# A change to a kernel

A Trainium2 kernel in raw Bass. Each change is traced through the code before it is run; then its result is given, and at the end why.

## The inputs

From the reference program:

~~~python
kernel_name = 'mk_dlrm_tower_d1_rec_r8_e3bb91'
~~~

The reference program's inputs, by name, type and shape:

~~~text
r_bottom_output: float32 [2048, 128]
ids: int32 [2048, 26]
tbl_0: float32 [125000, 128]
tbl_1: float32 [12500, 128]
tbl_2: float32 [12500, 128]
tbl_3: float32 [1000, 128]
tbl_4: float32 [1000, 128]
tbl_5: float32 [12500, 128]
tbl_6: float32 [1250, 128]
tbl_7: float32 [12500, 128]
tbl_8: float32 [12500, 128]
tbl_9: float32 [1000, 128]
tbl_10: float32 [1250, 128]
tbl_11: float32 [12500, 128]
tbl_12: float32 [12500, 128]
tbl_13: float32 [1000, 128]
tbl_14: float32 [1000, 128]
tbl_15: float32 [12500, 128]
tbl_16: float32 [1250, 128]
tbl_17: float32 [1000, 128]
tbl_18: float32 [1250, 128]
tbl_19: float32 [12500, 128]
tbl_20: float32 [1000, 128]
tbl_21: float32 [1000, 128]
tbl_22: float32 [1000, 128]
tbl_23: float32 [1000, 128]
tbl_24: float32 [1000, 128]
tbl_25: float32 [1000, 128]
W_top1: float32 [479, 512]
b_top1: float32 [512]
W_top2: float32 [512, 256]
b_top2: float32 [256]
W_top3: float32 [256, 1]
~~~

## The kernel

This version passes the check below.

~~~python
from contextlib import ExitStack
import concourse.bass as bass
from concourse import mybir
P = 128
D = 128
BATCH = 2048
TABLES = 26
SLOTS = TABLES + 1
BLOCK_TILES = 4
BLOCKS = BATCH // (P * BLOCK_TILES)
TILES = BLOCKS * BLOCK_TILES
BLOCK = P * BLOCK_TILES
HIDDEN1, HIDDEN2 = 512, 256
M1, M2 = HIDDEN1 // P, HIDDEN2 // P
ONEHOT = [3, 4, 9, 13, 14, 17, 20, 21]
ONEHOT_ROWS = 1000
CHUNKS = 8
ACT_CHUNK = 5
ROW_PARTS = ONEHOT_ROWS // CHUNKS
NH = len(ONEHOT)
GATHERED = [f for f in range(TABLES) if f not in ONEHOT]
NG = len(GATHERED)
SLOT_TABLES = GATHERED + ONEHOT
GROUP = 4
GROUPS = -(-NG // GROUP)
SIZES = [min(GROUP, NG - GROUP * g) for g in range(GROUPS)]
BLOCK_GROUPS = BLOCK_TILES * GROUPS
RING = 2
QUADRANT = 32
GRAM = SLOTS - 1
TABLE_RING = 4
COLUMNS_FROM = [15, 19, 23, 11]
PAIR_TILES = 4
COLUMN_ROWS = [c + PAIR_TILES - 1 for c in COLUMNS_FROM]
ASIDE = 10
ASIDE_MOVES = [(7, 4, 10), (3, 4, 6), (1, 2, 2)]
FREE_ROW = QUADRANT * 3 + COLUMN_ROWS[3]
assert FREE_ROW + sum(n for _, _, n in ASIDE_MOVES) == P
K1 = PAIR_TILES + 1
F32 = mybir.dt.float32
F32R = mybir.dt.float32r
I32 = mybir.dt.int32
ALU = mybir.AluOpType
ACT = mybir.ActivationFunctionType
def dlrm_tower(nc, xT, ids, onehot_ids, row_numbers, gathered, onehot_tables, w1, b1, w2, b2, w3, out):
    with ExitStack() as ctx:
        def sb(name, shape, dt=F32):
            return ctx.enter_context(nc.sbuf_tensor(name, shape, dt))
        def psum(name, shape):
            return ctx.enter_context(nc.psum_tensor(name, shape, F32))
        def sem(name):
            return ctx.enter_context(nc.semaphore(name))
        identity = sb("identity", [P, P])
        index = [sb(f"index{h}", [P, 2 * NG], I32) for h in range(2)]
        rows = sb("rows", [P, RING, NG, D])
        features = sb("features", [P, BLOCK_TILES, P, SLOTS])
        bottom = sb("bottom", [P, BLOCK])
        bottom_hi = sb("bottom_hi", [P, BLOCK], F32R)
        bottom_lo = sb("bottom_lo", [P, BLOCK], F32R)
        row_number = sb("row_number", [P, CHUNKS + 2])
        distance = sb("distance", [P, BLOCK])
        table_raw = sb("table_raw", [P, 2, CHUNKS, D])
        table_hi = sb("table_hi", [P, TABLE_RING, CHUNKS, D], F32R)
        table_lo = sb("table_lo", [P, TABLE_RING, CHUNKS, D], F32R)
        wanted = sb("wanted", [P, 2, BLOCK], I32)
        pairs = sb("pairs", [P, 2, PAIR_TILES, P])
        aside = sb("aside", [P, 2, ASIDE, P])
        pairs_hi = sb("pairs_hi", [P, PAIR_TILES, BLOCK], F32R)
        pairs_lo = sb("pairs_lo", [P, PAIR_TILES, BLOCK], F32R)
        w1_hi = sb("w1_hi", [P, K1, HIDDEN1], F32R)
        w1_lo = sb("w1_lo", [P, K1, HIDDEN1], F32R)
        w2_hi = sb("w2_hi", [P, M1, HIDDEN2], F32R)
        w2_lo = sb("w2_lo", [P, M1, HIDDEN2], F32R)
        b1_sb = sb("b1_sb", [P, M1])
        b2_sb = sb("b2_sb", [P, M2])
        w3_sb = sb("w3_sb", [P, M2])
        h1 = sb("h1", [P, 2, BLOCK])
        y_sb = sb("y_sb", [1, BLOCK])
        onehot = sb("onehot", [P, CHUNKS, BLOCK], F32R)
        h1_hi = onehot[:, 0:M1]
        h1_lo = onehot[:, M1:2 * M1]
        h2 = aside[:, 1].rearrange("p c n -> p (c n)")[:, 0:M2 * BLOCK].rearrange("p (m n) -> p m n", m=M2)
        w1_raw = aside[:].rearrange("p r c n -> p (r c n)").rearrange("p (k n) -> p k n", k=K1)
        w2_raw = h1[:].rearrange("p r n -> p (r n)").rearrange("p (k n) -> p k n", k=M1)
        turned = psum("turned", [P, 2, GROUP, P])
        gram = psum("gram", [P, 2, P // 4, QUADRANT])
        acc = psum("acc", [P, 2, BLOCK])
        index_landed = [sem(f"index_landed{h}") for h in range(2)]
        rows_landed = [[sem(f"rows_landed{r}_{g}") for g in range(GROUPS)] for r in range(RING)]
        bottom_landed = sem("bottom_landed")
        raw_landed = [sem(f"raw_landed{r}") for r in range(2)]
        wanted_landed = [sem(f"wanted_landed{r}") for r in range(2)]
        w1_landed = sem("w1_landed")
        w2_landed = sem("w2_landed")
        small_landed = sem("small_landed")
        row_number_landed = sem("row_number_landed")
        aside_landed = [sem(f"aside_landed{r}") for r in range(2)]
        out_landed = sem("out_landed")
        identity_zero = sem("identity_zero")
        identity_ready = sem("identity_ready")
        transposed = sem("transposed")
        grammed = sem("grammed")
        onehot_used = sem("onehot_used")
        accumulated = sem("accumulated")
        turned_out = sem("turned_out")
        act_regrouped = sem("act_regrouped")
        acc_out = sem("acc_out")
        table_high = sem("table_high")
        distance_ready = sem("distance_ready")
        act_chunk_ready = sem("act_chunk_ready")
        weights_high = sem("weights_high")
        dve_regrouped = sem("dve_regrouped")
        table_split = sem("table_split")
        onehot_ready = sem("onehot_ready")
        weights_split = sem("weights_split")
        cleared = sem("cleared")
        slot0_ready = sem("slot0_ready")
        bottom_high = sem("bottom_high")
        bottom_split = sem("bottom_split")
        pairs_high = sem("pairs_high")
        pairs_split = sem("pairs_split")
        h1_high = sem("h1_high")
        h1_split = sem("h1_split")
        gate = {name: sem(f"gate_{name}") for name in ("sp", "pool", "act")}
        PRIME_TRANSPOSED = RING * GROUPS
        PRIME_TURNED = 2
        PRIME_GRAMMED = BLOCK_TILES
        PRIME_REGROUPED = 2
        PRIME_PAIRS = 2
        PRIME_H1 = 2
        PRIME_OUT = 16
        MLP_FILLS = M1 + M2 + 1
        ALL = slice(0, BLOCK)
        LAST_PASSES = (slice(0, BLOCK - P), slice(BLOCK - P, BLOCK))
        ACT_QUADRANTS = (2, 3, 3, 3)
        def fills_before(b):
            return b * (NH + MLP_FILLS) + NH
        def fills_before_round(r):
            return 0 if isinstance(r, int) and r == 0 else fills_before(r - 1)
        def at_least(eng, semaphore, count):
            if not (isinstance(count, int) and count <= 0):
                eng.wait_ge(semaphore, count)
        def gated(eng, name, semaphore, count):
            at_least(eng, semaphore, count)
            if not isinstance(count, int):
                eng.sem_inc(gate[name], 1)
        block = ctx.enter_context(nc.Block())
        @block.sync
        def _(sp):
            def load_raw(r, i):
                at_least(sp, table_split, r * NH + (i - 1 if i >= 2 else 0))
                sp.dma_start(table_raw[0:ROW_PARTS, i % 2], onehot_tables[i].rearrange("(p c) d -> p c d", c=CHUNKS)
                             ).then_inc(raw_landed[i % 2], 16)
            def load_wanted(r, i):
                used = r * NH + (i - 1 if i >= 2 else 0)
                gated(sp, "sp", onehot_ready, used * (CHUNKS - 1))
                gated(sp, "sp", act_chunk_ready, used)
                sp.dma_start(wanted[:, i % 2, :], onehot_ids[i:i + 1, bass.ds(r * BLOCK, BLOCK)].to_broadcast([P, BLOCK])
                             ).then_inc(wanted_landed[i % 2], 16)
            def load_bottom(b):
                gated(sp, "sp", bottom_split, b)
                sp.dma_start(bottom[:], xT[:, bass.ds(b * BLOCK, BLOCK)]).then_inc(bottom_landed, 16)
            def load_index(b, h):
                for r in range(RING):
                    for g in range(GROUPS):
                        gated(sp, "sp", rows_landed[r][g], 16 * SIZES[g] * (2 * (b - 1) + h + 1))
                sp.dma_start(index[h][:], ids[bass.ds(b, 1), h].rearrange("o p i -> (o p) i")).then_inc(
                    index_landed[h], 16)
            def move_aside(b, q):
                sp.wait_ge(act_regrouped, b * BLOCK_TILES + q + 1 + PRIME_REGROUPED)
                sp.wait_ge(dve_regrouped, b * BLOCK_TILES + q + 1 + PRIME_REGROUPED)
                row = FREE_ROW
                for c, columns, n in ASIDE_MOVES:
                    sp.dma_start(pairs[row:row + n, q % 2, 0:columns, :],
                                 aside[0:n, q % 2, c - 1:c - 1 + columns, :]).then_inc(aside_landed[q % 2], 16)
                    row += n
            sp.dma_start(index[0][:], ids[0, 0]).then_inc(index_landed[0], 16)
            load_wanted(0, 0)
            sp.dma_start(row_number[:], row_numbers).then_inc(row_number_landed, 16)
            load_raw(0, 1)
            load_wanted(0, 1)
            sp.dma_start(index[1][:], ids[0, 1]).then_inc(index_landed[1], 16)
            for i in range(2, NH):
                load_raw(0, i)
                load_wanted(0, i)
                if i == 2:
                    load_bottom(0)
            sp.dma_start(w1_raw, w1).then_inc(w1_landed, 16)
            sp.dma_start(w2_raw, w2).then_inc(w2_landed, 16)
            for to, of in ((b1_sb, b1), (b2_sb, b2), (w3_sb, w3)):
                sp.dma_start(to[:], of).then_inc(small_landed, 16)
            with sp.Fori(0, BLOCKS - 1) as b:
                for i in range(2):
                    load_raw(b + 1, i)
                    load_wanted(b + 1, i)
                load_index(b + 1, 0)
                load_bottom(b + 1)
                move_aside(b, 0)
                move_aside(b, 1)
                load_raw(b + 1, 2)
                move_aside(b, 2)
                load_raw(b + 1, 3)
                move_aside(b, 3)
                load_index(b + 1, 1)
                for i in range(2, NH):
                    load_wanted(b + 1, i)
                    if i + 2 < NH:
                        load_raw(b + 1, i + 2)
            for q in range(BLOCK_TILES):
                move_aside(BLOCKS - 1, q)
            sp.wait_ge(out_landed, 16 * (BLOCKS + 1) + PRIME_OUT)
        @block.gpsimd
        def _(pool):
            pool.memset(identity[:], 0.0).then_inc(identity_zero, 1)
            pool.wait_ge(identity_zero, 1)
            pool.affine_select(out=identity[:], in_=identity[:], compare_op=ALU.not_equal, fill=1.0,
                               base=0, pattern=[[-1, P]], channel_multiplier=1).then_inc(identity_ready, 1)
            with pool.Fori(0, BLOCKS) as b:
                for q in range(BLOCK_TILES):
                    if q % 2 == 0:
                        pool.wait_ge(index_landed[q // 2], b * 16 + 16)
                    for g in range(GROUPS):
                        if g == 0:
                            gated(pool, "pool", transposed, b * BLOCK_GROUPS + q * GROUPS + 2)
                        if g == 2:
                            gated(pool, "pool", transposed, b * BLOCK_GROUPS + (q + 1) * GROUPS)
                        for f in range(GROUP * g, GROUP * g + SIZES[g]):
                            at = (q % 2) * NG + f
                            pool.indirect_dma_start(
                                out=rows[:, q % RING, f, :], out_offset=None, in_=gathered[f],
                                in_offset=bass.IndirectOffsetOnAxis(ap=index[q // 2][:, at:at + 1], axis=0),
                            ).then_inc(rows_landed[q % RING][g], 16)
        TURN_SAMPLES = 16
        TURN_TABLE = NH - GROUPS - 1
        TURN_STEPS = (1, 3)
        @block.tensor
        def _(pe):
            pe.sem_inc(transposed, PRIME_TRANSPOSED)
            pe.sem_inc(grammed, PRIME_GRAMMED)
            def transpose_group(b, q, g):
                n = q * GROUPS + g
                pe.wait_ge(rows_landed[q % RING][g], 16 * SIZES[g] * (2 * b + q // 2 + 1))
                pe.wait_ge(turned_out, b * BLOCK_GROUPS + n - 1 + PRIME_TURNED)
                for i in range(SIZES[g]):
                    last = pe.transpose(turned[:, n % 2, i, :], rows[:, q % RING, GROUP * g + i, :], identity[:])
                last.then_inc(transposed, 1)
            def onehot_lookups(r, turn=None):
                for i in range(NH):
                    base = fills_before_round(r)
                    at_least(pe, acc_out, base if i == 0 else base + i - 1)
                    at_least(pe, table_split, r * NH + i + 1)
                    for c in range(CHUNKS):
                        if c != ACT_CHUNK:
                            pe.wait_ge(onehot_ready, (r * NH + i) * (CHUNKS - 1) + c + (1 if c < ACT_CHUNK else 0))
                        else:
                            pe.wait_ge(act_chunk_ready, r * NH + i + 1)
                        pe.matmul(acc[:, i % 2, :], table_hi[0:ROW_PARTS, i % TABLE_RING, c, :], onehot[0:ROW_PARTS, c, :],
                                  start=(c == 0), stop=False)
                        last = pe.matmul(acc[:, i % 2, :], table_lo[0:ROW_PARTS, i % TABLE_RING, c, :],
                                         onehot[0:ROW_PARTS, c, :], start=False, stop=(c == CHUNKS - 1))
                        if c < CHUNKS - 1:
                            last.then_inc(onehot_used, 1)
                        if turn and c == CHUNKS // 2 and 0 <= i - TURN_TABLE < GROUPS:
                            turn(i - TURN_TABLE)
                    last.then_inc(accumulated, 1)
            def gram_tile(b, q, turn=None):
                pe.wait_ge(turned_out, b * BLOCK_GROUPS + (q + 1) * GROUPS + PRIME_TURNED)
                pe.wait_ge(act_regrouped, b * BLOCK_TILES + q - 1 + PRIME_REGROUPED)
                pe.wait_ge(dve_regrouped, b * BLOCK_TILES + q - 1 + PRIME_REGROUPED)
                for i in range(P):
                    at = QUADRANT * (i % 4)
                    last = pe.matmul(gram[at:at + GRAM, q % 2, i // 4, 0:GRAM],
                                     features[:, q, i, 0:GRAM], features[:, q, i, 1:SLOTS], start=True, stop=True)
                    if turn and (i + 1) % TURN_SAMPLES == 0 and (i + 1) // TURN_SAMPLES <= GROUPS:
                        turn((i + 1) // TURN_SAMPLES - 1)
                last.then_inc(grammed, 1)
            def product(to, w_hi, w_lo, x_hi, x_lo, first, last):
                pe.matmul(to, w_hi, x_hi, start=first, stop=False)
                pe.matmul(to, w_hi, x_lo, start=False, stop=False)
                return pe.matmul(to, w_lo, x_hi, start=False, stop=last)
            def mlp(b, samples, fill, base, turn=None):
                first_pass = samples.start == 0
                tiles = samples.stop // P
                h1_before = b * M1 + (0 if first_pass else M1) + PRIME_H1
                pe.wait_ge(bottom_split, b + 1)
                for m in range(M1):
                    pe.wait_ge(acc_out, base + max(fill - 1, 0))
                    to = acc[:, fill % 2, samples]
                    at = slice(m * P, (m + 1) * P)
                    for step, k in enumerate((PAIR_TILES, *range(PAIR_TILES))):
                        if k == 0 and m == 0:
                            pe.wait_ge(pairs_split, b * BLOCK_TILES + tiles + PRIME_PAIRS)
                        x_hi, x_lo = ((bottom_hi[:, samples], bottom_lo[:, samples]) if k == PAIR_TILES
                                      else (pairs_hi[:, k, samples], pairs_lo[:, k, samples]))
                        last = product(to, w1_hi[:, k, at], w1_lo[:, k, at], x_hi, x_lo,
                                       k == PAIR_TILES, k == PAIR_TILES - 1)
                        if turn and step in TURN_STEPS and m * len(TURN_STEPS) + TURN_STEPS.index(step) < GROUPS:
                            turn(m * len(TURN_STEPS) + TURN_STEPS.index(step))
                    last.then_inc(accumulated, 1)
                    fill += 1
                pe.wait_ge(acc_out, base + fill)
                at = [slice(m * P, (m + 1) * P) for m in range(M2)]
                for k, m in [(k, m) for ks in (range(M1 - 1), (M1 - 1,)) for m in range(M2) for k in ks]:
                    if m == 0:
                        pe.wait_ge(h1_split, h1_before + k + 1)
                    last = product(acc[:, (fill + m) % 2, samples], w2_hi[:, k, at[m]], w2_lo[:, k, at[m]],
                                   h1_hi[:, k, samples], h1_lo[:, k, samples], k == 0, k == M1 - 1)
                    if k == M1 - 1:
                        last.then_inc(accumulated, 1)
                fill += M2
            def output_layer(samples, fill, base):
                pe.wait_ge(acc_out, base + fill)
                for k in range(M2):
                    last = pe.matmul(acc[0:1, fill % 2, samples], w3_sb[:, k:k + 1], h2[:, k, samples],
                                     start=(k == 0), stop=(k == M2 - 1))
                last.then_inc(accumulated, 1)
            def first_gram(b, after_group1=None):
                def between(g):
                    transpose_group(b, 2, g)
                    if g == 1 and after_group1:
                        after_group1()
                pe.wait_ge(slot0_ready, b + 1)
                gram_tile(b, 0, between)
            def block_steps(b, more):
                if more:
                    gram_tile(b, 1, lambda g: transpose_group(b, 3, g))
                    gram_tile(b, 2)
                    gram_tile(b, 3)
                    onehot_lookups(b + 1, lambda g: transpose_group(b, BLOCK_TILES, g))
                    mlp(b, ALL, NH, fills_before(b), lambda g: transpose_group(b, BLOCK_TILES + 1, g))
                    first_gram(b + 1, lambda: output_layer(ALL, NH + MLP_FILLS - 1, fills_before(b)))
                else:
                    gram_tile(b, 1)
                    gram_tile(b, 2)
                    mlp(b, LAST_PASSES[0], 0, fills_before(b))
                    output_layer(LAST_PASSES[0], MLP_FILLS - 1, fills_before(b))
                    for g in range(GROUPS):
                        transpose_group(b, 3, g)
                    gram_tile(b, 3)
                    mlp(b, LAST_PASSES[1], MLP_FILLS, fills_before(b))
                    output_layer(LAST_PASSES[1], 2 * MLP_FILLS - 1, fills_before(b))
            onehot_lookups(0)
            pe.wait_ge(identity_ready, 1)
            for q in range(2):
                for g in range(GROUPS):
                    transpose_group(0, q, g)
            pe.wait_ge(acc_out, NH)
            pe.wait_ge(cleared, 1)
            pe.wait_ge(weights_split, 2)
            first_gram(0)
            with pe.Fori(0, BLOCKS - 1) as b:
                block_steps(b, True)
            block_steps(BLOCKS - 1, False)
        def regroup(copy, q, quadrants):
            for s in quadrants:
                def of(n, c, columns):
                    return gram[QUADRANT * s:QUADRANT * s + n, q % 2, :, c - 1:c - 1 + columns].rearrange(
                        "f t k -> f k t")
                def to(t, start, n, columns):
                    return t[start:start + n, q % 2, 0:columns, :].rearrange("f k (t s) -> f s k t", s=4)[:, s]
                copy(to(aside, 0, ASIDE, ASIDE), of(ASIDE, 1, ASIDE))
                for j in range(4):
                    last = copy(to(pairs, QUADRANT * j, COLUMN_ROWS[j], PAIR_TILES),
                                of(COLUMN_ROWS[j], COLUMNS_FROM[j], PAIR_TILES))
            return last
        @block.scalar
        def _(act):
            act.sem_inc(turned_out, PRIME_TURNED)
            act.sem_inc(act_regrouped, PRIME_REGROUPED)
            act.sem_inc(out_landed, PRIME_OUT)
            def turned_group(b, q, g):
                if g == 0:
                    act.wait_ge(grammed, b * BLOCK_TILES + q + 1 - BLOCK_TILES + PRIME_GRAMMED)
                n = q * GROUPS + g
                act.wait_ge(transposed, b * BLOCK_GROUPS + n + 1 + PRIME_TRANSPOSED)
                at = 1 + GROUP * g
                nc.scalar.copy(features[:, q % BLOCK_TILES, :, at:at + SIZES[g]].rearrange("d b f -> d f b"),
                               turned[:, n % 2, 0:SIZES[g], :]).then_inc(turned_out, 1)
            def turned_tile(b, q):
                for g in range(GROUPS):
                    turned_group(b, q, g)
            def regroup_tile(b, q):
                act.wait_ge(grammed, b * BLOCK_TILES + q + 1 + PRIME_GRAMMED)
                act.wait_ge(pairs_split, b * BLOCK_TILES + q - 1 + PRIME_PAIRS)
                regroup(nc.scalar.copy, q, range(ACT_QUADRANTS[q])).then_inc(act_regrouped, 1)
            def table_high_part(r, i):
                uses = (NH + 1 - i % 2) // 2
                act.wait_ge(raw_landed[i % 2], 16 * (r * uses + i // 2 + 1))
                if i >= TABLE_RING:
                    act.wait_ge(accumulated, fills_before_round(r) + i + 1 - TABLE_RING)
                nc.scalar.copy(table_hi[0:ROW_PARTS, i % TABLE_RING], table_raw[0:ROW_PARTS, i % 2]).then_inc(
                    table_high, 1)
            def act_chunk(r, i):
                act.wait_ge(wanted_landed[i % 2], 16 * (r * ((NH + 1 - i % 2) // 2) + i // 2 + 1))
                at_least(act, act_chunk_ready, r * NH + i)
                nc.scalar.activation(distance[0:ROW_PARTS, :], wanted[0:ROW_PARTS, i % 2, :], ACT.Abs,
                                     bias=row_number[0:ROW_PARTS, CHUNKS:CHUNKS + 1]).then_inc(distance_ready, 1)
                act.wait_ge(distance_ready, r * NH + i + 1)
                if i >= 1:
                    act.wait_ge(onehot_used, (r * NH + i - 1) * (CHUNKS - 1) + ACT_CHUNK + 1)
                nc.scalar.activation(onehot[0:ROW_PARTS, ACT_CHUNK, :], distance[0:ROW_PARTS, :], ACT.Relu, scale=-1.0,
                                     bias=row_number[0:ROW_PARTS, CHUNKS + 1:CHUNKS + 2]).then_inc(act_chunk_ready, 1)
            def onehot_out(r, turned_of=None):
                for i in range(NH):
                    if turned_of and 0 <= i - TURN_TABLE < GROUPS:
                        turned_of(i - TURN_TABLE)
                    if i + 1 < NH:
                        act_chunk(r, i + 1)
                    act.wait_ge(accumulated, fills_before_round(r) + i + 1)
                    nc.scalar.copy(features[:, :, :, 1 + NG + i].rearrange("d q b -> d (q b)"),
                                   acc[:, i % 2, :]).then_inc(acc_out, 1)
                    if i + TABLE_RING < NH:
                        table_high_part(r, i + TABLE_RING)
            def mlp_out(b, samples, fill, base, turned_of=None):
                h1_before = b * M1 + (0 if samples.start == 0 else M1) + PRIME_H1
                for m in range(M1):
                    if turned_of:
                        for g in range(m * len(TURN_STEPS), min((m + 1) * len(TURN_STEPS), GROUPS)):
                            turned_of(g)
                    act.wait_ge(accumulated, base + fill + 1)
                    act.wait_ge(h1_split, h1_before + m - 1)
                    nc.scalar.activation(h1[:, m % 2, samples], acc[:, fill % 2, samples], ACT.Relu,
                                         bias=b1_sb[:, m:m + 1]).then_inc(acc_out, 1)
                    fill += 1
                for m in range(M2):
                    act.wait_ge(accumulated, base + fill + 1)
                    nc.scalar.activation(h2[:, m, samples], acc[:, fill % 2, samples], ACT.Relu,
                                         bias=b2_sb[:, m:m + 1]).then_inc(acc_out, 1)
                    fill += 1
            def output(b, samples, fill, base):
                act.wait_ge(accumulated, base + fill + 1)
                act.wait_ge(out_landed, 16 * b + PRIME_OUT)
                nc.scalar.copy(y_sb[:, samples], acc[0:1, fill % 2, samples]).then_inc(acc_out, 1)
                gated(act, "act", acc_out, base + fill + 1)
                act.dma_start(out[:, bass.ds(b * BLOCK + samples.start, samples.stop - samples.start)],
                              y_sb[:, samples]).then_inc(out_landed, 16)
            def block_steps(b, more):
                for q in range(BLOCK_TILES):
                    if q == 3 and not more:
                        mlp_out(b, LAST_PASSES[0], 0, fills_before(b))
                        output(b, LAST_PASSES[0], MLP_FILLS - 1, fills_before(b))
                        turned_tile(b, 3)
                    regroup_tile(b, q)
                    if more:
                        if q == 0:
                            turned_tile(b, 3)
                        if q == 1:
                            act_chunk(b + 1, 0)
                        table_high_part(b + 1, q)
                if more:
                    onehot_out(b + 1, lambda g: turned_group(b, BLOCK_TILES, g))
                    mlp_out(b, ALL, NH, fills_before(b), lambda g: turned_group(b, BLOCK_TILES + 1, g))
                    for g in range(GROUPS):
                        turned_group(b + 1, 2, g)
                        if g == 1:
                            output(b, ALL, NH + MLP_FILLS - 1, fills_before(b))
                else:
                    mlp_out(b, LAST_PASSES[1], MLP_FILLS, fills_before(b))
                    output(b, LAST_PASSES[1], 2 * MLP_FILLS - 1, fills_before(b))
            act.dma_start(table_raw[0:ROW_PARTS, 0], onehot_tables[0].rearrange("(p c) d -> p c d", c=CHUNKS)
                          ).then_inc(raw_landed[0], 16)
            table_high_part(0, 0)
            act.wait_ge(row_number_landed, 16)
            act_chunk(0, 0)
            for i in range(1, TABLE_RING):
                table_high_part(0, i)
            onehot_out(0)
            turned_tile(0, 0)
            act.wait_ge(w1_landed, 16)
            nc.scalar.copy(w1_hi[:], w1_raw).then_inc(weights_high, 1)
            act.wait_ge(w2_landed, 16)
            nc.scalar.copy(w2_hi[:], w2_raw).then_inc(weights_high, 1)
            turned_tile(0, 1)
            act.wait_ge(small_landed, 3 * 16)
            act.wait_ge(cleared, 1)
            act.wait_ge(weights_split, 2)
            turned_tile(0, 2)
            with act.Fori(0, BLOCKS - 1) as b:
                block_steps(b, True)
            block_steps(BLOCKS - 1, False)
        @block.vector
        def _(dve):
            dve.sem_inc(dve_regrouped, PRIME_REGROUPED)
            dve.sem_inc(pairs_split, PRIME_PAIRS)
            dve.sem_inc(h1_split, PRIME_H1)
            def table_low_part(r, i):
                dve.wait_ge(table_high, r * NH + i + 1)
                dve.tensor_tensor(table_lo[0:ROW_PARTS, i % TABLE_RING], table_raw[0:ROW_PARTS, i % 2],
                                  table_hi[0:ROW_PARTS, i % TABLE_RING], ALU.subtract).then_inc(table_split, 1)
            def onehot_chunk(r, i, c):
                if c == ACT_CHUNK:
                    return
                if c == 0:
                    uses = (NH + 1 - i % 2) // 2
                    dve.wait_ge(wanted_landed[i % 2], 16 * (r * uses + i // 2 + 1))
                if i >= 1:
                    if c < CHUNKS - 1:
                        dve.wait_ge(onehot_used, (r * NH + i - 1) * (CHUNKS - 1) + c + 1)
                    else:
                        dve.wait_ge(accumulated, fills_before_round(r) + i)
                dve.tensor_scalar(onehot[0:ROW_PARTS, c, :], wanted[0:ROW_PARTS, i % 2, :],
                                  row_number[0:ROW_PARTS, c:c + 1], None, ALU.is_equal).then_inc(onehot_ready, 1)
            def onehots(r, i):
                if i >= TABLE_RING:
                    table_low_part(r, i)
                for c in range(CHUNKS):
                    onehot_chunk(r, i, c)
            def fill_slot0(b):
                dve.wait_ge(bottom_landed, 16 * (b + 1))
                dve.tensor_copy(features[:, :, :, 0].rearrange("d q b -> d (q b)"), bottom[:]).then_inc(slot0_ready, 1)
            def split_bottom(b):
                dve.tensor_copy(bottom_hi[:], bottom[:]).then_inc(bottom_high, 1)
                dve.wait_ge(bottom_high, b + 1)
                dve.tensor_tensor(bottom_lo[:], bottom[:], bottom_hi[:], ALU.subtract).then_inc(bottom_split, 1)
            def regroup_tile(b, q):
                dve.wait_ge(grammed, b * BLOCK_TILES + q + 1 + PRIME_GRAMMED)
                dve.wait_ge(pairs_split, b * BLOCK_TILES + q - 1 + PRIME_PAIRS)
                regroup(dve.tensor_copy, q, range(ACT_QUADRANTS[q], 4)).then_inc(dve_regrouped, 1)
            def split_tile(b, q):
                dve.wait_ge(act_regrouped, b * BLOCK_TILES + q + 1 + PRIME_REGROUPED)
                dve.wait_ge(dve_regrouped, b * BLOCK_TILES + q + 1 + PRIME_REGROUPED)
                dve.wait_ge(aside_landed[q % 2], 16 * len(ASIDE_MOVES) * (2 * b + q // 2 + 1))
                at = slice(q * P, (q + 1) * P)
                dve.tensor_copy(pairs_hi[:, :, at], pairs[:, q % 2]).then_inc(pairs_high, 1)
                dve.wait_ge(pairs_high, b * BLOCK_TILES + q + 1)
                dve.tensor_tensor(pairs_lo[:, :, at], pairs[:, q % 2], pairs_hi[:, :, at],
                                  ALU.subtract).then_inc(pairs_split, 1)
            def split_h1(b, samples, base, done):
                for m in range(M1):
                    dve.wait_ge(acc_out, base + m + 1)
                    dve.tensor_copy(h1_hi[:, m, samples], h1[:, m % 2, samples]).then_inc(h1_high, 1)
                    dve.wait_ge(h1_high, b * M1 + done + m + 1)
                    dve.tensor_tensor(h1_lo[:, m, samples], h1[:, m % 2, samples], h1_hi[:, m, samples],
                                      ALU.subtract).then_inc(h1_split, 1)
            def block_steps(b, more):
                for q in range(BLOCK_TILES):
                    regroup_tile(b, q)
                    if more:
                        for c in range(3 * q, min(3 * q + 3, CHUNKS)):
                            onehot_chunk(b + 1, 0, c)
                    if 0 < q < 3:
                        split_tile(b, q - 1)
                    if more and q in LOW_PARTS:
                        for i in LOW_PARTS[q]:
                            table_low_part(b + 1, i)
                    if not more and q == 2:
                        split_tile(b, 2)
                        split_h1(b, LAST_PASSES[0], fills_before(b), 0)
                if more:
                    for i in range(1, NH):
                        onehots(b + 1, i)
                        if i == 1:
                            for k in range(LOW_AHEAD, TABLE_RING):
                                table_low_part(b + 1, k)
                        if i in SPLIT_AFTER:
                            split_tile(b, SPLIT_AFTER[i])
                    split_h1(b, ALL, fills_before(b) + NH, 0)
                    fill_slot0(b + 1)
                    split_bottom(b + 1)
                else:
                    split_tile(b, 3)
                    split_h1(b, LAST_PASSES[1], fills_before(b) + MLP_FILLS, M1)
            LOW_PARTS = {1: (0,), 2: (1, 2)}
            LOW_AHEAD = 3
            SPLIT_AFTER = {2: 2, 4: 3}
            dve.memset(pairs[:], 0.0).then_inc(cleared, 1)
            dve.wait_ge(row_number_landed, 16)
            onehots(0, 0)
            for i in range(TABLE_RING):
                table_low_part(0, i)
                if i:
                    onehots(0, i)
            for i in range(TABLE_RING, NH):
                onehots(0, i)
            fill_slot0(0)
            split_bottom(0)
            dve.wait_ge(weights_high, 2)
            dve.tensor_tensor(w1_lo[:], w1_raw, w1_hi[:], ALU.subtract).then_inc(weights_split, 1)
            dve.tensor_tensor(w2_lo[:], w2_raw, w2_hi[:], ALU.subtract).then_inc(weights_split, 1)
            dve.wait_ge(weights_split, 2)
            dve.wait_ge(cleared, 1)
            with dve.Fori(0, BLOCKS - 1) as b:
                block_steps(b, True)
            block_steps(BLOCKS - 1, False)
def layer1_rows():
    import numpy as np
    feature = [0] + [1 + t for t in SLOT_TABLES]
    number = {}
    for f in range(SLOTS):
        for g in range(f + 1, SLOTS):
            number[f, g] = number[g, f] = len(number) // 2
    at = np.full((P, PAIR_TILES), -1)
    for k in range(PAIR_TILES):
        for j in range(4):
            g = COLUMNS_FROM[j] + k
            for f in range(g):
                at[QUADRANT * j + f, k] = number[feature[f], feature[g]]
        row = FREE_ROW
        for c, columns, n in ASIDE_MOVES:
            if k < columns:
                for f in range(c + k):
                    at[row + f, k] = number[feature[f], feature[c + k]]
            row += n
    return at, len(number) // 2
def kernel(**inputs):
    import numpy as np
    import concourse.bacc as bacc
    from concourse.bass_utils import run_bass_kernel_spmd
    a = {name: np.asarray(v) for name, v in inputs.items()}
    at, pairs = layer1_rows()
    w1 = np.zeros((P, K1, HIDDEN1), np.float32)
    w1[:, :PAIR_TILES][at >= 0] = a["W_top1"][at[at >= 0]]
    w1[:, PAIR_TILES] = a["W_top1"][pairs:]
    row_numbers = np.arange(P * CHUNKS, dtype=np.float32).reshape(P, CHUNKS)
    row_numbers = np.concatenate([row_numbers, -row_numbers[:, ACT_CHUNK:ACT_CHUNK + 1], np.ones((P, 1), np.float32)], axis=1)
    arrays = {
        "in_xT": a["r_bottom_output"].T,
        "in_ids": a["ids"][:, GATHERED].reshape(BLOCKS, 2, 2, P, NG).transpose(0, 1, 3, 2, 4).reshape(BLOCKS, 2, P, 2 * NG),
        "in_onehot_ids": a["ids"][:, ONEHOT].T,
        "in_row_numbers": row_numbers,
        "in_w1": w1,
        "in_b1": a["b_top1"].reshape(M1, P).T,
        "in_w2": a["W_top2"].reshape(M1, P, HIDDEN2).transpose(1, 0, 2),
        "in_b2": a["b_top2"].reshape(M2, P).T,
        "in_w3": a["W_top3"].reshape(M2, P).T,
    }
    for f in range(TABLES):
        arrays[f"in_tbl_{f}"] = a[f"tbl_{f}"]
    arrays = {name: np.ascontiguousarray(x) for name, x in arrays.items()}
    nc = bacc.Bacc("TRN2", target_bir_lowering=False, num_devices=1)
    ap = {name: nc.dram_tensor(name, x.shape, mybir.dt.from_np(x.dtype), kind="ExternalInput").ap()
          for name, x in arrays.items()}
    out = nc.dram_tensor("out", (BATCH, 1), F32, kind="ExternalOutput").ap()
    dlrm_tower(nc, ap["in_xT"], ap["in_ids"], ap["in_onehot_ids"], ap["in_row_numbers"],
               [ap[f"in_tbl_{f}"] for f in GATHERED], [ap[f"in_tbl_{f}"] for f in ONEHOT],
               ap["in_w1"], ap["in_b1"], ap["in_w2"], ap["in_b2"], ap["in_w3"],
               out.rearrange("n o -> o n"))
    r = run_bass_kernel_spmd(nc, [arrays], core_ids=[0])
    return r.results[0]["out"]
~~~

## The check

Each version is built for the chip and then run in the instruction-level simulator with its race detector on. The run must end, and the outputs must be finite and agree with the reference within bounds. A version can fail by a data race, a semaphore race, a deadlock, NaN or inf, wrong values, a read of memory that it has not written, or a refusal by the build. The simulator fills memory that was never written with NaN and refuses most reads of bytes that still belong to an earlier tile. The race detector takes semaphore waits and drains, with what follows from them, as order. Queue order serves between TensorE's matmuls and transposes, except in the row-tile case below; on another engine it does not order a compute instruction's write after an earlier compute instruction's read, whatever the distance. It also counts as data races, when nothing orders them, two engines on one PSUM bank and 32-partition quadrant, reads included; two matmuls from different row tiles of one tiling mode into one bank and quadrant; and two Pool instructions in which different Q7 cores both read or both write the same 16 partitions, the cores being counted from each operand's start partition. A wait on an engine's compute instruction covers its earlier compute instructions. Most reads of SBUF or PSUM bytes last written under another tensor's name are refused, padding included.

## Change 1, to the kernel above

~~~diff
--- before.py
+++ after.py
@@ -29,6 +29,7 @@
 QUADRANT = 32
 GRAM = SLOTS - 1
 TABLE_RING = 4
+TABLES_AHEAD = TABLE_RING - 1
 COLUMNS_FROM = [15, 19, 23, 11]
 PAIR_TILES = 4
 COLUMN_ROWS = [c + PAIR_TILES - 1 for c in COLUMNS_FROM]
@@ -200,12 +201,13 @@
                 load_raw(b + 1, 2)
                 move_aside(b, 2)
                 load_raw(b + 1, 3)
+                load_raw(b + 1, 4)
                 move_aside(b, 3)
                 load_index(b + 1, 1)
                 for i in range(2, NH):
                     load_wanted(b + 1, i)
-                    if i + 2 < NH:
-                        load_raw(b + 1, i + 2)
+                    if i + 3 < NH:
+                        load_raw(b + 1, i + 3)
             for q in range(BLOCK_TILES):
                 move_aside(BLOCKS - 1, q)
             sp.wait_ge(out_landed, 16 * (BLOCKS + 1) + PRIME_OUT)
@@ -409,8 +411,8 @@
                     act.wait_ge(accumulated, fills_before_round(r) + i + 1)
                     nc.scalar.copy(features[:, :, :, 1 + NG + i].rearrange("d q b -> d (q b)"),
                                    acc[:, i % 2, :]).then_inc(acc_out, 1)
-                    if i + TABLE_RING < NH:
-                        table_high_part(r, i + TABLE_RING)
+                    if i + TABLES_AHEAD < NH:
+                        table_high_part(r, i + TABLES_AHEAD)
             def mlp_out(b, samples, fill, base, turned_of=None):
                 h1_before = b * M1 + (0 if samples.start == 0 else M1) + PRIME_H1
                 for m in range(M1):
@@ -446,7 +448,8 @@
                             turned_tile(b, 3)
                         if q == 1:
                             act_chunk(b + 1, 0)
-                        table_high_part(b + 1, q)
+                        if q < TABLES_AHEAD:
+                            table_high_part(b + 1, q)
                 if more:
                     onehot_out(b + 1, lambda g: turned_group(b, BLOCK_TILES, g))
                     mlp_out(b, ALL, NH, fills_before(b), lambda g: turned_group(b, BLOCK_TILES + 1, g))
@@ -462,7 +465,7 @@
             table_high_part(0, 0)
             act.wait_ge(row_number_landed, 16)
             act_chunk(0, 0)
-            for i in range(1, TABLE_RING):
+            for i in range(1, TABLES_AHEAD):
                 table_high_part(0, i)
             onehot_out(0)
             turned_tile(0, 0)
@@ -501,10 +504,10 @@
                 dve.tensor_scalar(onehot[0:ROW_PARTS, c, :], wanted[0:ROW_PARTS, i % 2, :],
                                   row_number[0:ROW_PARTS, c:c + 1], None, ALU.is_equal).then_inc(onehot_ready, 1)
             def onehots(r, i):
-                if i >= TABLE_RING:
-                    table_low_part(r, i)
                 for c in range(CHUNKS):
                     onehot_chunk(r, i, c)
+                if TABLES_AHEAD <= i + 2 < NH:
+                    table_low_part(r, i + 2)
             def fill_slot0(b):
                 dve.wait_ge(bottom_landed, 16 * (b + 1))
                 dve.tensor_copy(features[:, :, :, 0].rearrange("d q b -> d (q b)"), bottom[:]).then_inc(slot0_ready, 1)
@@ -549,9 +552,6 @@
                 if more:
                     for i in range(1, NH):
                         onehots(b + 1, i)
-                        if i == 1:
-                            for k in range(LOW_AHEAD, TABLE_RING):
-                                table_low_part(b + 1, k)
                         if i in SPLIT_AFTER:
                             split_tile(b, SPLIT_AFTER[i])
                     split_h1(b, ALL, fills_before(b) + NH, 0)
@@ -561,16 +561,15 @@
                     split_tile(b, 3)
                     split_h1(b, LAST_PASSES[1], fills_before(b) + MLP_FILLS, M1)
             LOW_PARTS = {1: (0,), 2: (1, 2)}
-            LOW_AHEAD = 3
             SPLIT_AFTER = {2: 2, 4: 3}
             dve.memset(pairs[:], 0.0).then_inc(cleared, 1)
             dve.wait_ge(row_number_landed, 16)
             onehots(0, 0)
-            for i in range(TABLE_RING):
+            for i in range(TABLES_AHEAD):
                 table_low_part(0, i)
-                if i:
-                    onehots(0, i)
-            for i in range(TABLE_RING, NH):
+                if i == 1:
+                    onehots(0, 1)
+            for i in range(2, NH):
                 onehots(0, i)
             fill_slot0(0)
             split_bottom(0)
~~~

### Trace

1. Diff hunks in order.
- Constant: adds `TABLES_AHEAD = 3`; `TABLE_RING` stays 4.
- SP loop: `load_raw(b + 1, 4)` moves ahead of `move_aside(b, 3)`, and the later loop loads raw `i + 3`. Touches `table_raw` slot `i % 2`, `raw_landed`, and waits on `table_split`.
- ACT `onehot_out`: converts table `i + 3` instead of `i + 4`. Touches `table_hi`, `table_high`.
- ACT `block_steps`: tables 0..2 are converted ahead instead of 0..3.
- ACT prologue: tables 0, 1, 2 are converted before `onehot_out(0)`.
- DVE `onehots`: the low part now follows the chunks and belongs to table `i + 2`, for 3 <= i + 2 < 8. Touches `table_lo`, `table_raw`, `table_split`.
- DVE `block_steps`: the extra low part of table 3 after i == 1 goes; `LOW_AHEAD` goes.
- DVE prologue: low parts 0..2 in a loop, with `onehots(0, 1)` inside it at i == 1, then onehots 2..7.

2. Names and counts. `LOW_AHEAD` has no remaining use. `TABLES_AHEAD` is a module constant defined before the function. No operand shape, dtype or buffer size changes, so operand legality and space are unaffected.

3. ACT order of `table_high`. Prologue: 0, 1, 2. In `onehot_out`, i = 0 adds 3, i = 1 adds 4, up to i = 4 adding 7; i = 5 gives 8, not below NH. That is 8 increments in table order, so `table_high >= r*8 + i + 1` names table i. In steady rounds q = 0, 1, 2 give tables 0..2 and `onehot_out` again gives 3..7.

4. Does ACT overwrite a `table_hi` slot still in use? Table 4 takes slot 0 and is written after `accumulated` has reached base + 2; it needs base + 1 for table 0. Table 7 takes slot 3 after base + 5; it needs base + 4. Table 3 in round r takes slot 3 after base + 1, long after the previous round's table 7. This closes with `act.wait_ge(accumulated, fills_before_round(r) + i + 1)`. The DVE write of `table_lo` waits on `table_high`, which follows those ACT waits.

5. DVE order of `table_split`, steady rounds. `LOW_PARTS = {1: (0,), 2: (1, 2)}` gives 0, 1, 2. Then `onehots(b + 1, i)` for i = 1..5 gives 3, 4, 5, 6, 7, and i = 6 and 7 give none. The order is 0..7, eight increments.

6. DVE order, round 0. `onehots(0, 0)`: i + 2 = 2, and `TABLES_AHEAD <= 2` is false, so no low part. Loop i = 0: low 0. Loop i = 1: low 1, then `onehots(0, 1)`, whose tail has i + 2 = 3, so it issues `table_low_part(0, 3)`. Loop i = 2: low 2. Then onehots 2..5 issue 4, 5, 6, 7. The order is 0, 1, 3, 2, 4, 5, 6, 7. The total is still 8, but the third increment belongs to table 3 and the fourth to table 2.

7. Can low 3 get there at all, or does it block? It waits `table_high >= 4`. ACT reaches high 3 after `accumulated >= 1`. PE table 0 needs `table_split >= 1` (low 0), onehots 0 and ACT chunk 0, all issued earlier. ACT's `act_chunk(0, 1)` needs wanted 1, loaded early. High 3 needs raw 3, whose SP load waits `table_split >= 2` (lows 0 and 1). All can happen, so there is no deadlock here.

8. Does PE read `table_lo` slot 2 before low 2? PE table 2 waits `table_split >= 3`, which low 3 now meets. Before its first matmul, though, it also waits `onehot_ready >= 2*7 + 1 = 15`, an increment of `onehots(0, 2)`, which DVE issues after low 2. A wait on that instruction covers earlier ones of the engine, so PE is safe. Table 3 waits `table_split >= 4`, by which time both lows are done.

9. Does SP overwrite `table_raw` too early in round 0? `load_raw` waits `table_split, r * NH + (i - 1 if i >= 2 else 0)`. For i = 4 that is 3, and the destination is `table_raw[0:ROW_PARTS, 0]`, slot 4 % 2 = 0. Slot 0 then holds table 2, read by ACT's high 2 and by DVE's low 2: `table_raw[0:ROW_PARTS, i % 2]` with i = 2. High 2 precedes high 3, which precedes low 3, so it is covered. Low 2 is the fourth `table_split` increment, while the DMA is released at 3, by low 3.

10. Is there any other order between low 2's read and that DMA's write? The SP instructions in front are `load_wanted(0, 3)`, waiting `onehot_ready >= 14` and `act_chunk_ready >= 2`. Value 14 is the end of `onehots(0, 1)`, issued before low 3 and low 2. `load_raw(0, 3)` waits for 2. None covers low 2. In the other direction low 2 waits only `table_high >= 3`, not `raw_landed[0]` at 48. So DVE reads 125 partitions of slot 0 while the DMA of table 4 may write them. The Trainium skill describes engines as independent processors joined only by semaphores, so nothing else separates the two accesses.

11. Other loads. `load_raw(0, 3)` at 2 needs low 1: the first two increments are lows 0 and 1, so it is covered. `load_raw(0, 5)` at 4 needs low 3: covered. From there the counts name the right tables again.

12. Is it a semaphore race? All `table_split` increments come from DVE in program order, each low part a separate instruction, so the wait for 3 is met by one definite increment, low 3. The fault is a data access, not an ambiguous wait.

13. Steady SP order. `load_raw(b + 1, 4)` waits r*8 + 3, that is low 2, issued at DVE q = 2 after high 2 at ACT q = 2. High 2 needs raw 2, released by low 0 and issued before `move_aside(b, 2)`. No part needs `move_aside(b, 3)`, which follows. Later, raw 5 needs low 3 after onehots 1 (wanted 1 already loaded); raw 6 needs low 4 after onehots 2 (wanted 2 ahead of it); raw 7 needs low 5 after onehots 3 (wanted 3 ahead). High 5 needs `act_chunk(3)` and wanted 3, also ahead. No cycle appears.

14. Weighing. The steady rounds hold and the build has no new objection. The prologue swaps lows 2 and 3, so `load_raw(0, 4)` is released one low part early and its write to `table_raw` slot 0 is unordered with the DVE read for `table_lo` of table 2. The missing order exists on every schedule. The DMA's latency may let low 2 read the right bytes, so values might survive, but the detector should report a data race first.

Verdict before the run: it fails with a data race (chance of passing: 4 in 100).

### Result

The version failed with a data race.

~~~text
RaceCondition: Single-core race (core 0)
WRITE(table_raw) without proper synchronization with prior op READ(table_raw) which is DVE instruction #19, but this WRITE is only synchronized with DVE instructions through #18. The current op is SDMA packets on HWDGE queue of SP (qSPDynamicHW) engines 0,1,2,3,4 (#11 on engine 0).
Prior Instruction I-3537 : DVE TensorTensor wait:S[table_high]>=3 out=[dt.float32r@table_lo_set+2048:[[4096, 125], [1, 1024]]] in=[dt.float32@table_raw_set:[[2048, 125], [1, 1024]], dt.float32r@table_hi_set+2048:[[4096, 125], [1, 1024]]] op=AluOpType.subtract  update:S[table_split]++1
Current Instruction I-70 :  SP DMACopy wait:S[table_split]>=3 out=[dt.float32@table_raw_set:[[2048, 125], [1, 1024]]] in=[dt.float32@in_tbl_14_set:[[1024, 125], [1, 1024]]] queue=qSPDynamicHW mode=Copy oob_is_err=True cce_op=AluOpType.bypass single_packet=False ant_dge_precooked=True  update:S[raw_landed0]+=16
~~~

## Trying a fix

Steps 6, 9 and 10 found this fault: DVE #19, waiting `table_high` >= 3, is low 2, while I-70 loads table 4 once `table_split` >= 3, met by low 3 (#18). The repair must place low 2 before `onehots(0, 1)`, whose tail issues low 3.

~~~diff
--- before.py
+++ after.py
@@ -568,5 +568,5 @@
             for i in range(TABLES_AHEAD):
                 table_low_part(0, i)
-                if i == 1:
+                if i == 2:
                     onehots(0, 1)
             for i in range(2, NH):
~~~

Low parts in round 0 now run 0, 1, 2, 3 and on to 7, so `table_split` >= 3 covers low 2's read. The new risk is a deadlock, since low 2 precedes `onehots(0, 1)`. It needs high 2 from the ACT prologue and raw 2, which SP loads after low 0; neither needs `onehots(0, 1)`. Later low parts depend only on earlier one-hot rounds. A hidden second race is the smaller remaining doubt. Chance of passing: 94 in 100.

The patched version passed the check.

The run confirms that the race is gone and the prologue does not deadlock; the patched version was not run on a chip. The patch cures the fault and keeps the change. It gives up round 0's table 1 comparisons ahead of low 2. "must place low 2 before `onehots(0, 1)`" is too strong: after lows 0 and 1, low 2 ahead of low 3 is what the count of 3 needs, and a wait that counts low 2 would serve too. "depend only on earlier one-hot rounds" is false: low 3 also needs raw 3, released by low 1.

## Why change 1 failed

A wait for a count covers, of the counted engine, only the instructions up to the one whose increment reaches it; the message shows this with "only synchronized with DVE instructions through #18". `load_raw` counts `table_split` as if low parts ran in table order.

In the passing kernel before the change they did: the prologue loop called `table_low_part(0, i)` ahead of `onehots(0, i)`, and `onehots` issued a low part only for `i >= TABLE_RING`.

A chip could be harmed (not run): the Trainium skill's overview calls unsynchronised access to one memory a real hazard. By its timings the 1024-element fp32 subtract takes about 1.2 µs, against about 0.6 µs to an HWDGE DMA's first byte.

The trace in hindsight. Steps 6, 9 and 10 decided it, and they hold; step 10 also showed that `onehot_ready` >= 14 covers no low 2. Recounting gives seven DVE chunks per table, 125 partitions, and 15 for PE's first `onehot_ready` wait on table 2, all as stated. The message bears out step 14's forecast that the race would be reported first; whether the values would have survived, it does not show. Step 13, which found no cycle, is consistent with the patched version, which keeps the steady rounds unchanged; so is step 7, though the patched prologue issues low 3 after low 2.

To carry over. When a change moves a step that increments a counter, write out the order of the increments on every path, the prologue included, and check each counting wait for which buffer's last reader the n-th increment now stands for.
